# A change to a kernel

A Trainium2 kernel in Tile. Each change is traced through the code before it is run; then its result is given, and at the end why.

## The inputs

From the reference program:

~~~python
kernel_name = 'mk_perceiver_d1_seqx_r4_b6d09a'
~~~

The reference program's inputs, by name, type and shape:

~~~text
x: float32 [1, 128, 512]
ctx_2048: float32 [1, 12544, 512]
L0_xattn_Wq: float32 [512, 2048]
L0_xattn_Wk: float32 [512, 2048]
L0_xattn_Wv: float32 [512, 2048]
L0_xattn_Wo: float32 [2048, 512]
L0_attn_log_decay: float32 [16]
L0_attn_Wq: float32 [512, 512]
L0_attn_Wk: float32 [512, 512]
L0_attn_Wv: float32 [512, 512]
L0_attn_Wo: float32 [512, 512]
L0_attn_Wg1: float32 [512, 32]
L0_attn_Wg2: float32 [32, 512]
L0_attn_norm_w: float32 [512]
L0_ffn_w1: float32 [2048, 512]
L0_ffn_b1: float32 [2048]
L0_ffn_ln_g: float32 [2048]
L0_ffn_ln_b: float32 [2048]
L0_ffn_w2: float32 [512, 2048]
L0_ffn_b2: float32 [512]
~~~

## The kernel

This version passes the check below.

~~~python
from contextlib import ExitStack
import concourse.bass as bass
import concourse.tile as tile
from concourse import bass_isa, mybir
from concourse.masks import make_identity
from concourse._compat import with_exitstack
F32 = mybir.dt.float32
F32R = mybir.dt.float32r
BF16 = mybir.dt.bfloat16
I32 = mybir.dt.int32
AF = mybir.ActivationFunctionType
ALU = mybir.AluOpType
AX = mybir.AxisListType
P = 128
D = 512
NC = D // P
H = 16
HD = 128
LHD = D // H
G = 4
NG = H // G
S = 12544
NP = S // (2 * P)
FF = 2048
NF = FF // P
EPS = 1e-5
MAGIC = 12582912.0
@with_exitstack
def tile_perceiver_layer(
    ctx: ExitStack,
    tc: tile.TileContext,
    x: bass.AP,
    c: bass.AP,
    cT: bass.AP,
    x_wq: bass.AP,
    x_wkT: bass.AP,
    x_wv: bass.AP,
    x_wo: bass.AP,
    log_decay: bass.AP,
    a_wq: bass.AP,
    a_wk: bass.AP,
    a_wv: bass.AP,
    a_wo: bass.AP,
    a_wg1: bass.AP,
    a_wg2: bass.AP,
    a_norm_w: bass.AP,
    w1T: bass.AP,
    b1: bass.AP,
    ln_g: bass.AP,
    ln_b: bass.AP,
    w2T: bass.AP,
    b2: bass.AP,
    out: bass.AP,
):
    nc = tc.nc
    PSUM = bass.MemoryType.PSUM
    const = ctx.enter_context(tc.tile_pool(name="const", bufs=1))
    small = ctx.enter_context(tc.tile_pool(name="small", bufs=8))
    dram = ctx.enter_context(tc.tile_pool(name="dram", bufs=1, space=bass.MemoryType.DRAM))
    x0 = const.tile([P, D], F32, name="x0")
    nc.sync.dma_start(out=x0, in_=x)
    x1 = const.tile([P, D], F32, name="x1")
    m12 = const.tile([P, 2], F32, name="m12")
    ident = const.tile([P, P], F32, name="ident")
    make_identity(nc, ident)
    seq = tc.keep_in_program_order
    left = const.tile([P, 24], F32, name="left")
    edge = ctx.enter_context(tc.tile_pool(name="edge", bufs=1, side="right"))
    right = edge.tile([P, 24], F32, name="right")
    eps_t, eps2, magic = left[:, 0:1], right[:, 0:1], right[:, 1:2]
    nc.vector.memset(eps_t, EPS)
    nc.vector.memset(eps2, EPS * EPS)
    nc.vector.memset(magic, MAGIC)
    zeros = const.tile([P, 512], BF16, name="zeros")
    nc.vector.memset(zeros, 0.0)
    def keep_warm(pool, n):
        pw = pool.tile([P, 512], F32, tag="w", name="pw")
        for _ in range(n):
            seq(nc.tensor.matmul(pw, lhsT=zeros[:, :P], rhs=zeros, start=True, stop=True))
    def col(name):
        return small.tile([P, 1], F32, tag="col_" + name, name=name)
    def row_rsqrt(src, mult=1.0):
        t = small.tile(list(src.shape), F32, tag="rsq", name="rsq")
        nc.scalar.activation(t, src, AF.Sqrt, scale=mult, bias=eps_t)
        r = small.tile(list(src.shape), F32, tag="rsr", name="rsr")
        nc.vector.reciprocal(r, t)
        return r
    def layernorm(dst, src, width):
        n = width // 512
        st = small.tile([P, n, 6], F32, tag="bn", name="bn")
        for i in range(n):
            nc.vector.bn_stats(out=st[:, i, :], in_=src[:, i * 512 : (i + 1) * 512])
        mv = small.tile([P, 2], F32, tag="mv", name="mv")
        nc.vector.bn_aggr(out=mv, in_=st)
        r = row_rsqrt(mv[:, 1:2])
        nc.vector.tensor_scalar(dst, src, mv[:, 0:1], r, ALU.subtract, ALU.mult)
    sc_d = [[dram.tile([P, 2, 1024], F32, name=f"sc{i}_{f}") for f in range(2)] for i in range(NP)]
    S1, S2, S3, S4, A11, A12, A22, A21 = range(8)
    B11, T2, T3, T1, T4, B21, B22 = range(7)
    att = ExitStack()
    mbp = att.enter_context(tc.tile_pool(name="mb", bufs=1))
    iop = att.enter_context(tc.tile_pool(name="io", bufs=3))
    ctp = att.enter_context(tc.tile_pool(name="ct", bufs=2))
    mxp = att.enter_context(tc.tile_pool(name="mx", bufs=1))
    p1x = ExitStack()
    tmp = p1x.enter_context(tc.tile_pool(name="tmp", bufs=1))
    kqx = ExitStack()
    kq1p = ctx.enter_context(tc.tile_pool(name="kq1", bufs=1, side="right"))
    kq0p = kqx.enter_context(tc.tile_pool(name="kq0", bufs=1, side="right"))
    kq = {}
    def right(f, s, n):
        if (f, s) not in kq:
            kq[f, s] = (kq0p, kq1p)[f].tile([P, 2, 2, 512], F32R, name=f"kq{f}_{s}")
        return kq[f, s][:, n, :, :]
    def spare(s, shape):
        return kq1p.tile(shape, F32, name=f"kq1_{s}")
    def in_turn(i, instruction):
        return seq(instruction) if i < 2 else instruction
    def load_ct(i):
        if i == 1:
            raw = spare(B22, [P, 8, 2, P])
        else:
            raw = ctp.tile([P, 8, 2, P], F32, tag="raw", name="ctr", bufs=1)
        nc.sync.dma_start(out=raw[:, A11:, :, :], in_=cT[i])
        return raw
    def sum_ct(raw, i):
        r = lambda s: raw[:, s, :, :]
        in_turn(i, nc.vector.tensor_tensor(r(S1), r(A21), r(A22), ALU.add))
        in_turn(i, nc.vector.tensor_tensor(r(S3), r(A11), r(A21), ALU.subtract))
        in_turn(i, nc.vector.tensor_tensor(r(S2), r(S1), r(A11), ALU.subtract))
        seq(nc.vector.tensor_tensor(r(S4), r(A12), r(S2), ALU.subtract))
    def high_ct(raw, i):
        hi = ctp.tile([P, 7, 2, P], F32R, tag="hi", name="cth")
        in_turn(i, nc.scalar.copy(hi, raw[:, :7, :, :]))
        return hi
    def low_ct(raw, i, hi, lo=None):
        if lo is None:
            lo = ctp.tile([P, 7, 2, P], F32R, tag="lo", name="ctl")
        in_turn(i, nc.vector.tensor_tensor(lo, raw[:, :7, :, :], hi, ALU.subtract))
        return hi, lo
    with tc.tile_pool(name="ps_pro", bufs=2, space=PSUM) as ps_pro:
        def load_w(h2):
            hs = slice(h2 * 256, (h2 + 1) * 256)
            room = {2: B11, 3: B21, 6: T1, 7: T4}
            if h2 in room:
                both = spare(room[h2], [P, 2, 1024])
                wq = both[:, 0, :].rearrange("p (c e) -> p c e", c=NC)
                wk = both[:, 1, :].rearrange("p (h d) -> p h d", h=2)
            else:
                wq = ctp.tile([P, NC, 256], F32, tag="hi", name="wq")
                wk = ctp.tile([P, 2, D], F32, tag="lo", name="wk")
            nc.sync.dma_start(out=wq, in_=x_wq[:, hs].rearrange("(c p) e -> p c e", p=P))
            nc.sync.dma_start(out=wk, in_=x_wkT[hs, :].rearrange("(h p) d -> p h d", p=P))
            return wq, wk
        keep_warm(ps_pro, 9)
        ws = [load_w(h2) for h2 in range(4)]
        raws = [load_ct(0)]
        xn = mxp.tile([P, D], F32, tag="mx1", name="xn")
        layernorm(xn, x0, D)
        warm = const.tile([P, 1], F32, name="warm")
        seq(nc.scalar.activation(warm, x0[:, 0:1], AF.Exp))
        xnT = tmp.tile([P, NC, P], F32, tag="u3", name="xnT")
        pt = ps_pro.tile([P, NC, P], F32, tag="q", name="pt")
        for i in range(NC):
            nc.tensor.transpose(pt[:, i, :], xn[:, i * P : (i + 1) * P], ident)
        nc.vector.tensor_copy(xnT[:, :2, :], pt[:, :2, :])
        nc.scalar.copy(xnT[:, 2:, :], pt[:, 2:, :])
        def project_q(h2):
            pq = ps_pro.tile([P, 2, P], F32, tag="q", name="pq")
            for j in range(2):
                for cc in range(NC):
                    nc.tensor.matmul(
                        pq[:, j, :],
                        lhsT=ws[h2][0][:, cc, j * HD : (j + 1) * HD],
                        rhs=xnT[:, cc, :],
                        start=(cc == 0),
                        stop=(cc == NC - 1),
                    )
            qT = tmp.tile([P, 2, P], F32, tag=("p1", "u2")[h2 % 2], name="qT")
            seq(nc.scalar.mul(qT, pq, HD**-0.5))
            return qT
        def project_k(h2, qT, b):
            pk = ps_pro.tile([P, 2, 2, 256], F32, tag="k", name="pk")
            for cc in range(NC):
                for j in range(2):
                    nc.tensor.matmul(
                        pk[:, cc // 2, cc % 2, j * P : (j + 1) * P],
                        lhsT=ws[h2][1][:, j, cc * P : (cc + 1) * P],
                        rhs=qT[:, j, :],
                        start=True,
                        stop=True,
                    )
            o = h2 % 2 * 256
            for a in range(2):
                seq(nc.scalar.copy(b[h2 // 2 % 2][:, a, :, o : o + 256], pk[:, a, :, :]))
        def put_high(f, s, v):
            in_turn(2 * f, nc.scalar.copy(right(f, s, 0), v))
        def put_low(f, s, v):
            in_turn(2 * f, nc.vector.tensor_tensor(right(f, s, 1), v, right(f, s, 0), ALU.subtract))
        def put(f, s, v):
            put_high(f, s, v)
            put_low(f, s, v)
        def operands(f, b):
            (b11, b21), (b12, b22) = ((t[:, 0, :, :], t[:, 1, :, :]) for t in b)
            t2 = mxp.tile([P, 2, 512], F32, tag=f"mx{f}", name="t2")
            sub = lambda out, x, y: in_turn(2 * f, nc.vector.tensor_tensor(out, x, y, ALU.subtract))
            sums = {
                T1: lambda: sub(b11, b12, b11),
                T2: lambda: sub(t2, b22, b11),
                T3: lambda: sub(b12, b22, b12),
                T4: lambda: sub(b21, b21, t2),
            }
            return sums, {B11: b11, B21: b21, B22: b22, T1: b11, T2: t2, T3: b12, T4: b21}
        def aside(h2):
            if h2 == 2:
                for s in (B11, B21):
                    put_high(0, s, ops[0][1][s])
                for s in (B11, B21):
                    put_low(0, s, ops[0][1][s])
                sum_ct(raws[0], 0)
            elif h2 == 3:
                cts[0] = high_ct(raws[0], 0)
                cts[0] = low_ct(raws[0], 0, cts[0], mbp.tile([P, 7, 2, P], F32R, name="mb"))
                sum_ct(raws[1], 1)
            elif h2 == 4:
                put_high(0, B22, ops[0][1][B22])
                ops[0][0][T1]()
                ops[0][0][T2]()
                put_high(0, T1, ops[0][1][T1])
                ops[0][0][T3]()
            elif h2 == 5:
                put_high(0, T2, ops[0][1][T2])
                put_high(0, T3, ops[0][1][T3])
                put_low(0, B22, ops[0][1][B22])
                put_low(0, T1, ops[0][1][T1])
                ops[0][0][T4]()
            elif h2 == 6:
                put_high(0, T4, ops[0][1][T4])
                cts[1] = high_ct(raws[1], 1)
                for s in (T2, T3, T4):
                    put_low(0, s, ops[0][1][s])
            elif h2 == 7:
                cts[1] = low_ct(raws[1], 1, cts[1])
                put(1, B11, ops[1][1][B11])
        cts, ops = {}, []
        qT = project_q(0)
        for h2 in range(8):
            if h2 < 4:
                if h2 % 2 == 0:
                    ws.append(load_w(4 + h2 // 2))
                elif h2 == 1:
                    raws.append(load_ct(1))
                else:
                    ws += [load_w(6), load_w(7)]
            nxt = project_q(h2 + 1) if h2 + 1 < 8 else None
            aside(h2)
            if h2 % 4 == 0:
                b = [iop.tile([P, 2, 2, 512], F32, tag="io", name="b") for _ in range(2)]
                ops.append(operands(h2 // 4, b))
            project_k(h2, qT, b)
            qT = nxt
    both = mbp.tile([P, 2, 1024], F32, name="mb")
    mb = [both[:, f, :] for f in range(2)]
    mx = [mxp.tile([P, 1024], F32, name=f"mx{f}") for f in range(2)]
    psx = ExitStack()
    ps_s = psx.enter_context(tc.tile_pool(name="ps_s", bufs=8, space=PSUM, reuse_waits="tile"))
    sums, parts_of = ops[1]
    def put_right(s):
        return lambda: put(1, s, parts_of[s])
    beside = [
        sums[T1], sums[T2], put_right(T2), sums[T3], put_right(T3), put_right(T1), put_right(B21), sums[T4],
        put_right(T4), put_right(B22),
    ]
    def more():
        if beside:
            beside.pop(0)()
    def scores(i, f, hi, lo):
        def product(ps, a, b, first):
            n = 0
            for cc in range(2):
                for lt, part in ((lo, 0), (hi, 1), (hi, 0)):
                    nc.tensor.matmul(
                        ps, lhsT=lt[:, a, cc, :], rhs=right(f, b, part)[:, cc, :], start=(first and n == 0), stop=(n == 5),
                        skip_group_check=True,
                    )
                    n += 1
            return ps
        def bank():
            return ps_s.tile([P, 512], F32, tag="s", name="ps")
        so = iop.tile([P, 2, 1024], F32, tag="io", name="so")
        c11, c12, c21, c22 = (so[:, j, b * 512 : (b + 1) * 512] for j in range(2) for b in range(2))
        p1s = tmp.tile([P, 512], F32, tag="p1", name="p1s")
        u2 = tmp.tile([P, 512], F32, tag="u2", name="u2")
        u3 = tmp.tile([P, 512], F32, tag="u3", name="u3")
        p1 = product(bank(), A11, B11, True)
        nc.scalar.copy(p1s, p1)
        p6 = product(bank(), S2, T2, True)
        more()
        nc.vector.tensor_tensor(u2, p6, p1s, ALU.add)
        more()
        p7 = product(bank(), S3, T3, True)
        nc.vector.tensor_tensor(u3, p7, u2, ALU.add)
        more()
        p5 = product(bank(), S1, T1, True)
        nc.vector.tensor_tensor(c22, p5, u3, ALU.add)
        more()
        p4 = product(bank(), A22, T4, True)
        nc.vector.tensor_tensor(c21, p4, u3, ALU.add)
        more()
        late = (i, f) == (NP - 1, 1)
        if i > 0 and not late:
            nc.vector.tensor_tensor(mx[f], mx[f], so[:, 1, :], ALU.max)
        product(p1, A12, B21, False)
        nc.scalar.copy(c11, p1)
        product(p5, S4, B22, False)
        def finish():
            nc.vector.tensor_tensor(c12, p5, u2, ALU.add)
            nc.sync.dma_start(out=sc_d[i][f], in_=so)
            if late:
                more()
                return
            nc.vector.tensor_tensor(mx[f], so[:, 1, :] if i == 0 else mx[f], so[:, 0, :], ALU.max)
        def last_max():
            for j in range(2):
                seq(nc.vector.tensor_tensor(mx[f], mx[f], so[:, j, :], ALU.max))
        return finish, last_max
    def weigh_operand(tag, n):
        return prp.tile([P, 1024], F32R, tag=tag, name=tag, bufs=n)
    def weigh(pu, j, ch, cl, ph, pl, first, last):
        for b in range(2):
            for cc in range(NC):
                cs = slice(cc * P, (cc + 1) * P)
                bs = slice(b * 512, (b + 1) * 512)
                for n, (lt, rt) in enumerate(((cl, ph), (ch, pl), (ch, ph))):
                    seq(
                        nc.tensor.matmul(
                            pu[b][cc], lhsT=lt[:, j, cs], rhs=rt[:, bs], start=(first and n == 0), stop=(last and n == 2)
                        )
                    )
    steps = [(f, i, j) for f in range(2) for i in range(NP) for j in range(2)]
    scs, ctx_raw, ctx_hi, ctx_lo, exps, high, low = {}, {}, {}, {}, {}, {}, {}
    def step(k):
        return steps[k] if k < len(steps) else (None, None, None)
    turn = iter(range(10**6))
    def weight_tile(shape):
        return kq1p.tile(shape, F32, name=f"kq1_{next(turn) % 3 + 4}")
    def load_scores(k):
        f, i, j = step(k)
        if j == 0:
            if (f, i) == (0, 2):
                scs[f, i] = weight_tile([P, 2, 1024])
            else:
                scs[f, i] = iop.tile([P, 2, 1024], F32, tag="io", name="si")
            nc.sync.dma_start(out=scs[f, i], in_=sc_d[i][f])
    def load_ctx(k):
        f, i, j = step(k)
        if j == 0:
            ctx_raw[f, i] = ctp.tile([P, 2, D], F32, tag="raw", name="cr", bufs=1)
            nc.sync.dma_start(out=ctx_raw[f, i], in_=c[i])
    def cut_hi(k):
        f, i, j = step(k)
        if j == 0:
            ctx_hi[f, i] = ctp.tile([P, 2, D], F32R, tag="hi", name="ch")
            seq(nc.scalar.copy(ctx_hi[f, i], ctx_raw[f, i]))
    def cut_lo(k):
        f, i, j = step(k)
        if j == 0:
            ctx_lo[f, i] = ctp.tile([P, 2, D], F32R, tag="lo", name="cl")
            seq(nc.vector.tensor_tensor(ctx_lo[f, i], ctx_raw[f, i], ctx_hi[f, i], ALU.subtract))
    def soften(k):
        f, i, j = step(k)
        if f is not None:
            exps[k] = scs[f, i][:, j, :]
            seq(nc.vector.tensor_tensor(exps[k], exps[k], mb[f], ALU.subtract))
            seq(nc.scalar.activation(exps[k], exps[k], AF.Exp))
    def high_part(k):
        if k < len(steps):
            high[k] = weigh_operand("ph", 3)
            seq(nc.scalar.copy(high[k], exps[k]))
    def low_part(k):
        if k < len(steps):
            low[k] = weigh_operand("pl", 3)
            seq(nc.vector.tensor_tensor(low[k], exps[k], high[k], ALU.subtract))
    def total(k):
        f, i, j = step(k)
        if f is not None:
            if i == 0 and j == 0:
                seq(nc.vector.tensor_copy(lsum[f], exps[k]))
            else:
                seq(nc.vector.tensor_tensor(lsum[f], lsum[f], exps[k], ALU.add))
    units = [(i, f) for f in range(2) for i in range(2)]
    units += [(i, f) for i in range(2, NP - 2) for f in range(2)]
    units += [(i, f) for f in range(2) for i in (NP - 2, NP - 1)]
    for i, f in units:
        if (i, f) == units[-2]:
            load_scores(0)
            load_ctx(0)
        if (i, f) == units[-1]:
            kqx.close()
            prx = ExitStack()
            prp = prx.enter_context(tc.tile_pool(name="pr", bufs=2, side="right", reuse_waits="tile"))
            soften(0)
            cut_hi(0)
            high_part(0)
            soften(1)
            high_part(1)
            beside = [
                lambda: None, lambda: cut_lo(0), lambda: low_part(0), lambda: None,
                lambda: low_part(1), lambda: None,
            ]
        if i + 1 not in cts and i + 1 < NP and i > 0:
            raw = load_ct(i + 1)
        finish, last_max = scores(i, f, *cts[i])
        finish()
        while beside and (i, f) == (1, 0):
            more()
        if i + 1 not in cts and i + 1 < NP and i > 0 and (f == 1 or i == NP - 2):
            sum_ct(raw, i + 1)
            cts[i + 1] = low_ct(raw, i + 1, high_ct(raw, i + 1))
        if (i, f) == (NP - 1, 0):
            nc.gpsimd.partition_all_reduce(mb[0], mx[0], P, bass_isa.ReduceOp.max)
    load_scores(2)
    load_ctx(2)
    psx.close()
    p1x.close()
    keep = ExitStack()
    keepp = keep.enter_context(tc.tile_pool(name="keep", bufs=1, reuse_waits="tile"))
    uT = [keepp.tile([P, NC, 1024], F32, name=f"uT{f}") for f in range(2)]
    lsum = [keepp.tile([P, 1024], F32, name=f"lsum{f}") for f in range(2)]
    rl = mb
    w1q = [kq1p.tile([P, 2, FF], BF16, name=f"kq1_{n}") for n in range(2)]
    w2q = [kq1p.tile([P, 8, D], BF16, name=f"kq1_{n + 2}") for n in range(2)]
    parts = const.tile([P, 2, 8], F32, name="parts")
    staged = {}
    def stage(n, half):
        t = weight_tile([P, 1024])
        if n == 0:
            nc.sync.dma_start(out=t, in_=w1T[half // 2 * P : (half // 2 + 1) * P, half % 2 * 1024 : (half % 2 + 1) * 1024])
        else:
            nc.sync.dma_start(
                out=t.rearrange("p (f d) -> p f d", f=2),
                in_=w2T[half * 256 : (half + 1) * 256, :].rearrange("(f p) d -> p f d", p=P),
            )
        staged[n, half] = t
    def magnitude(n, half):
        seq(
            nc.vector.tensor_reduce(
                parts[:, n, half : half + 1], staged.pop((n, half)), AX.X, ALU.add, apply_absolute_value=True
            )
        )
    def scale():
        part = small.tile([P, 2], F32, tag="part", name="part", bufs=1)
        seq(nc.vector.tensor_reduce(part, parts, AX.X, ALU.add))
        nc.gpsimd.partition_all_reduce(m12, part, P, bass_isa.ReduceOp.add)
    inv = const.tile([P, 2], F32, name="inv")
    def inverse():
        seq(nc.vector.tensor_scalar(m12, m12, 1.0 / (FF * D), EPS, ALU.mult, ALU.max))
        seq(nc.vector.reciprocal(inv, m12))
    def quantize(n, half, part):
        t = staged[n, half]
        if part == 0:
            seq(nc.vector.tensor_scalar(t, t, inv[:, n : n + 1], MAGIC, ALU.mult, ALU.add))
        elif part == 1:
            seq(nc.vector.tensor_scalar(t, t, MAGIC + 1.0, MAGIC - 1.0, ALU.min, ALU.max))
        else:
            if n == 0:
                dst = w1q[half // 4][:, half // 2 % 2, half % 2 * 1024 : (half % 2 + 1) * 1024]
            else:
                dst = w2q[half // 4][:, half % 4 * 2 : half % 4 * 2 + 2, :].rearrange("p f d -> p (f d)")
            seq(nc.vector.tensor_scalar_add(dst, staged.pop((n, half)), -MAGIC))
    def score_tile(shape):
        return iop.tile(shape, F32, tag="io", name="wt")
    def by_cols(w, g, room=weight_tile):
        t = room([P, NC, 512])
        nc.sync.dma_start(out=t, in_=w[:, g * 512 : (g + 1) * 512].rearrange("(c p) e -> p c e", p=P))
        return t
    def by_rows(w, g, room=weight_tile):
        t = room([P, 4, D])
        nc.sync.dma_start(out=t, in_=w[g * 512 : (g + 1) * 512, :].rearrange("(h p) d -> p h d", p=P))
        return t
    wv, wo = {}, {}
    jobs = {}
    def at(k, job, *args):
        jobs.setdefault(k, []).append((job, args))
    chunks = [(n, half) for n in range(2) for half in range(8)]
    for q, (n, half) in enumerate(chunks):
        at(6 + q, stage, n, half)
        at(9 + q, magnitude, n, half)
        at(28 + 3 * q, stage, n, half)
        for part in range(3):
            at(33 + 3 * q + part, quantize, n, half, part)
    at(9 + len(chunks), scale)
    at(12 + len(chunks), inverse)
    def all_over(dst, src, op):
        seq(nc.vector.tensor_copy(src, src))
        nc.gpsimd.partition_all_reduce(dst, src, P, op)
    at(2 * NP - 12, all_over, mb[1], mx[1], bass_isa.ReduceOp.max)
    at(2 * NP + 6, lambda: all_over(rl[0], lsum[0], bass_isa.ReduceOp.add))
    for q in range(8):
        at(2 * NP + 10 + 3 * q, lambda q: seq(nc.vector.reciprocal(rl[0][:, q * P : (q + 1) * P], rl[0][:, q * P : (q + 1) * P])), q)
    at(2 * NP + 40, lambda: wv.update({0: by_cols(x_wv, 0)}))
    at(2 * NP + 44, lambda: wv.update({1: by_cols(x_wv, 1)}))
    at(2 * NP + 48, lambda: wo.update({0: by_rows(x_wo, 0)}))
    at(4 * NP - 4, lambda: wv.update({2: by_cols(x_wv, 2, score_tile)}))
    at(4 * NP - 3, lambda: wo.update({1: by_rows(x_wo, 1, score_tile)}))
    with tc.tile_pool(name="ps_u", bufs=1, space=PSUM, reuse_waits="tile") as ps_u:
        soften(2)
        total(0)
        load_scores(4)
        for k, (f, i, j) in enumerate(steps):
            first, last = i == 0 and j == 0, i == NP - 1 and j == 1
            if first:
                pu = [[None] * NC for _ in range(2)]
                for n in range(-1, 7):
                    pu[n // 4 % 2][n % 4] = ps_u.tile([P, 512], F32, name=f"pu{n % 8}")
            if k > 0 and first:
                for b in range(2):
                    for cc in range(NC):
                        dst = uT[f - 1][:, cc, b * 512 : (b + 1) * 512]
                        if cc % 2 == 0:
                            seq(nc.vector.tensor_copy(dst, old[b][cc]))
                        else:
                            seq(nc.scalar.copy(dst, old[b][cc]))
            high_part(k + 2)
            cut_hi(k + 2)
            soften(k + 3)
            cut_lo(k + 2)
            low_part(k + 2)
            total(k + 1)
            if k == 2:
                last_max()
            load_scores(k + 5)
            load_ctx(k + 4)
            weigh(pu, j, ctx_hi[f, i], ctx_lo[f, i], high.pop(k), low.pop(k), first, last)
            old = pu
            for job, args in jobs.pop(k, ()):
                job(*args)
        for b in range(2):
            for cc in range(NC):
                dst = uT[1][:, cc, b * 512 : (b + 1) * 512]
                if cc % 2 == 0:
                    nc.vector.tensor_copy(dst, old[b][cc])
                else:
                    nc.scalar.copy(dst, old[b][cc])
        nc.gpsimd.partition_all_reduce(rl[1], lsum[1], P, bass_isa.ReduceOp.add)
    prx.close()
    work = ctx.enter_context(tc.tile_pool(name="work", bufs=1, side="right", reuse_waits="tile"))
    def psum(name, bufs):
        return ctx.enter_context(tc.tile_pool(name=name, bufs=bufs, space=PSUM, reuse_waits="tile"))
    ps_w = psum("ps_w", 1)
    ps_m, ps_s, ps_v, ps_t = psum("ps_m", 2), psum("ps_o", 1), psum("ps_v", 2), psum("ps_t", 2)
    po = ps_s.tile([P, 512], F32, tag="s", name="po")
    identb = small.tile([P, P], BF16, tag="identb", name="identb", bufs=1)
    nc.vector.tensor_copy(identb, ident)
    cTs = {}
    def values(g):
        f, b = g // 2, g % 2
        pc = ps_m.tile([P, G, P], F32, tag="m", name="pc")
        for j in range(G):
            for cc in range(NC):
                seq(
                    nc.tensor.matmul(
                        pc[:, j, :],
                        lhsT=wv[g][:, cc, j * HD : (j + 1) * HD],
                        rhs=uT[f][:, cc, b * 512 + j * P : b * 512 + (j + 1) * P],
                        start=(cc == 0),
                        stop=(cc == NC - 1),
                    )
                )
        cTs[g] = work.tile([P, G, P], F32, tag="cT", name="cT", bufs=3)
        seq(
            nc.vector.tensor_tensor(
                cTs[g].rearrange("p a b -> p (a b)"), pc.rearrange("p a b -> p (a b)"),
                rl[f][:, b * 512 : (b + 1) * 512], ALU.mult,
            )
        )
    def outs(g):
        for j in range(G):
            h = g * G + j
            seq(nc.tensor.matmul(po, lhsT=cTs[g][:, j, :], rhs=wo[g][:, j, :], start=(h == 0), stop=(h == H - 1)))
    ld = small.tile([P, H], F32, tag="ld", name="ld", bufs=1)
    nc.sync.dma_start(out=ld, in_=log_decay.partition_broadcast(P))
    values(0)
    wv[3] = by_cols(x_wv, 3)
    for q in range(4):
        qs = slice(q * 256, (q + 1) * 256)
        seq(nc.vector.reciprocal(rl[1][:, qs], rl[1][:, qs]))
    values(1)
    wo[2] = by_rows(x_wo, 2)
    outs(0)
    wo[3] = by_rows(x_wo, 3)
    di = work.tile([P, P], I32, name="di")
    nc.gpsimd.iota(di, pattern=[[1, P]], base=0, channel_multiplier=-1)
    df = work.tile([P, P], F32, name="df")
    nc.vector.tensor_copy(df, di)
    nc.vector.tensor_scalar_max(df, df, 0.0)
    decay = ctp.tile([P, H, P], F32, tag="raw", name="decay", bufs=1)
    for h in range(H):
        nc.scalar.activation(decay[:, h, :], df, AF.Exp, scale=ld[:, h : h + 1])
    nc.gpsimd.affine_select(
        out=decay, in_=decay, pattern=[[0, H], [1, P]], compare_op=ALU.is_ge, fill=0.0, base=0, channel_multiplier=-1
    )
    values(2)
    outs(1)
    values(3)
    a_w = [by_cols(a_wk, 0)]
    outs(2)
    a_w.append(by_cols(a_wq, 0))
    outs(3)
    a_w.append(by_cols(a_wv, 0))
    wg1 = ctp.tile([P, NC, P], F32, tag="hi", name="wg1")
    nc.gpsimd.memset(wg1, 0.0)
    nc.sync.dma_start(out=wg1[:, :, :LHD], in_=a_wg1.rearrange("(c p) k -> p c k", p=P))
    wg2 = ctp.tile([P, D], F32, tag="hi", name="wg2")
    nc.gpsimd.memset(wg2, 0.0)
    nc.sync.dma_start(out=wg2[:LHD, :], in_=a_wg2)
    nwb = ctp.tile([P, 2, D], F32, tag="lo", name="nwb")
    nc.sync.dma_start(out=nwb[:, 0, :], in_=a_norm_w.partition_broadcast(P))
    nc.sync.dma_start(out=nwb[:, 1, :], in_=b2.partition_broadcast(P))
    rows = {}
    for name, ap in (("b1", b1), ("lg", ln_g), ("lb", ln_b)):
        rows[name] = iop.tile([P, FF], F32, tag="io", name="row_" + name)
        nc.sync.dma_start(out=rows[name], in_=ap.partition_broadcast(P))
    late = [keepp.tile([P, 8, 512], F32, name=f"uT{f}") for f in range(2)]
    qd = late[0][:, :4, :].rearrange("p e (r q) -> p e r q", r=4)
    nc.gpsimd.memset(qd, 0.0)
    keep_warm(ps_w, 12)
    nc.vector.tensor_tensor(x1, po, x0, ALU.add)
    def transposed(src, name):
        pt = ps_t.tile([P, NC, P], F32, tag="t", name="pt")
        dst = work.tile([P, NC, P], F32, tag="T", name=name, bufs=2)
        for i in range(NC):
            nc.tensor.transpose(pt[:, i, :], src[:, i * P : (i + 1) * P], ident)
        nc.vector.tensor_copy(dst[:, :2, :], pt[:, :2, :])
        nc.scalar.copy(dst[:, 2:, :], pt[:, 2:, :])
        return dst
    xa = work.tile([P, D], F32, tag="xa", name="xa")
    layernorm(xa, x1, D)
    xaT = transposed(xa, "xaT")
    def project_T(w):
        pp = ps_m.tile([P, NC, P], F32, tag="m", name="pp")
        for e in range(NC):
            for cc in range(NC):
                nc.tensor.matmul(
                    pp[:, e, :],
                    lhsT=w[:, cc, e * P : (e + 1) * P],
                    rhs=xaT[:, cc, :],
                    start=(cc == 0),
                    stop=(cc == NC - 1),
                )
        return pp
    def project(lhsT, w, n):
        pp = ps_v.tile([P, D], F32, tag="v", name="pp")
        for i in range(n):
            nc.tensor.matmul(pp, lhsT=lhsT[:, i, :], rhs=w[:, i, :], start=(i == 0), stop=(i == n - 1))
        return pp
    pq = project_T(a_w[1])
    for r in range(4):
        rr = slice(r * LHD, (r + 1) * LHD)
        nc.scalar.activation(qd[rr, :, r, :], pq[rr, :, :], AF.Silu)
    kT = late[1][:, 0, :].rearrange("p (e q) -> p e q", e=NC)
    nc.scalar.activation(kT, project_T(a_w[0]), AF.Silu)
    a_w.append(by_rows(a_wo, 0))
    v = late[1][:, 1, :]
    nc.scalar.activation(v, project(xaT, a_w[2], NC), AF.Silu)
    pg = ps_m.tile([P, P], F32, tag="m", name="pg")
    for cc in range(NC):
        nc.tensor.matmul(pg, lhsT=wg1[:, cc, :], rhs=xaT[:, cc, :], start=(cc == 0), stop=(cc == NC - 1))
    g1T = work.tile([P, P], F32, tag="g1T", name="g1T")
    nc.vector.tensor_copy(g1T, pg)
    pgate = ps_v.tile([P, D], F32, tag="v", name="pgate")
    nc.tensor.matmul(pgate, lhsT=g1T, rhs=wg2, start=True, stop=True)
    gate = late[1][:, 2, :]
    nc.scalar.activation(gate, pgate, AF.Sigmoid)
    seq(nc.scalar.activation(warm, eps_t, AF.Sqrt))
    po2 = ps_s.tile([P, 512], F32, tag="s", name="po2")
    for e in range(NC):
        psc = ps_m.tile([P, 4, P], F32, tag="m", name="psc")
        nc.tensor.matmul(psc, lhsT=kT[:, e, :], rhs=qd[:, e, :, :], start=True, stop=True)
        sc = late[1][:, 4 + e, :].rearrange("p (r q) -> p r q", r=4)
        nc.vector.tensor_tensor(sc, psc, decay[:, 4 * e : 4 * e + 4, :], ALU.mult)
        for r in range(4):
            cs = slice((4 * e + r) * LHD, (4 * e + r + 1) * LHD)
            nc.tensor.matmul(po2[:, cs], lhsT=sc[:, r, :], rhs=v[:, cs], start=True, stop=True)
    keep_warm(ps_w, 13)
    og = ctp.tile([P, 2, D], F32, tag="lo", name="og")
    nc.vector.tensor_tensor(og[:, 0, :], po2, gate, ALU.mult)
    sq = late[1][:, 3, :]
    nc.scalar.activation(sq, og[:, 0, :], AF.Square)
    nc.vector.tensor_tensor(og[:, 1, :], og[:, 0, :], nwb[:, 0, :], ALU.mult)
    ss = small.tile([P, H], F32, tag="ss", name="ss")
    nc.vector.tensor_reduce(ss, sq.rearrange("p (h e) -> p h e", h=H), AX.X, ALU.add)
    rg = row_rsqrt(ss, 1.0 / LHD)
    ogh = og[:, 1, :].rearrange("p (h e) -> p h e", h=H)
    nc.vector.tensor_tensor(ogh, ogh, rg.unsqueeze(2).broadcast_to([P, H, LHD]), ALU.mult)
    ogT = transposed(og[:, 1, :], "ogT")
    pp = ps_v.tile([P, D], F32, tag="v", name="pp")
    nc.tensor.matmul(pp, lhsT=ident, rhs=x1, start=True, stop=False)
    for i in range(NC):
        nc.tensor.matmul(pp, lhsT=ogT[:, i, :], rhs=a_w[3][:, i, :], start=False, stop=(i == NC - 1))
    keep_warm(ps_w, 26)
    x2 = late[1][:, 4, :]
    def quant_scales(am, c):
        top = col("top")
        seq(nc.vector.tensor_scalar(top, am, c, EPS, ALU.mult, ALU.max))
        s = col("s")
        seq(nc.vector.reciprocal(s, top))
        seq(nc.vector.tensor_scalar(s, s, 127.0, c, ALU.mult, ALU.mult))
        return s, top
    def taken_back(top, m):
        dq = col("dq")
        seq(nc.vector.tensor_scalar(dq, top, m, 1.0 / 127.0, ALU.mult, ALU.mult))
        return dq
    def rounded(dst, y, s, engine):
        if engine is nc.scalar:
            seq(nc.scalar.activation(y, y, AF.Identity, scale=s, bias=magic))
        else:
            seq(nc.vector.tensor_scalar(y, y, s, MAGIC, ALU.mult, ALU.add))
        seq(nc.vector.tensor_scalar(dst, y, -MAGIC, 127.0, ALU.add, ALU.min))
    def transposed_b(src):
        pt = ps_t.tile([P, NC, P], BF16, tag="t", name="ptb")
        for i in range(NC):
            seq(nc.tensor.transpose(pt[:, i, :], src[:, i * P : (i + 1) * P], identb))
        return pt
    def bounded(dst, pt):
        seq(nc.vector.tensor_scalar_max(dst, pt, -128.0))
    st1 = small.tile([P, 1, 6], F32, tag="bn", name="st1")
    seq(nc.vector.bn_stats(out=st1[:, 0, :], in_=pp))
    mv1 = small.tile([P, 2], F32, tag="mv", name="mv1")
    seq(nc.vector.bn_aggr(out=mv1, in_=st1))
    xf = work.tile([P, D], F32, tag="xa", name="xf")
    seq(nc.vector.tensor_scalar(xf, pp, mv1[:, 0:1], None, ALU.subtract))
    c1 = col("c1")
    seq(nc.scalar.activation(c1, mv1[:, 1:2], AF.Sqrt, scale=1.0 + EPS, bias=eps2))
    am1 = col("am")
    seq(nc.vector.tensor_reduce(am1, xf, AX.X, ALU.max, apply_absolute_value=True))
    seq(nc.vector.reciprocal(c1, c1))
    s1, top1 = quant_scales(am1, c1)
    xq = work.tile([P, D], BF16, tag="g1T", name="xq")
    rounded(xq, xf, s1, nc.vector)
    xqT = work.tile([P, NC, P], BF16, tag="xqT", name="xqT")
    ptx = transposed_b(xq)
    dq1 = taken_back(top1, m12[:, 0:1])
    bounded(xqT, ptx)
    seq(nc.vector.tensor_tensor(x2, pp, nwb[:, 1, :], ALU.add))
    hb = late[0][:, 4:, :].rearrange("p a b -> p (a b)")
    st = small.tile([P, 4, 6], F32, tag="bn4", name="st", bufs=1)
    fss = [slice(f * 512, (f + 1) * 512) for f in range(4)]
    for fs in fss:
        ph = ps_m.tile([P, 512], F32, tag="m", name="ph")
        for cc in range(NC):
            nc.tensor.matmul(ph, lhsT=xqT[:, cc, :], rhs=w1q[cc // 2][:, cc % 2, fs], start=(cc == 0), stop=(cc == NC - 1))
        nc.vector.scalar_tensor_tensor(hb[:, fs], ph, dq1, rows["b1"][:, fs], ALU.mult, ALU.add)
        seq(nc.scalar.activation(hb[:, fs], hb[:, fs], AF.Silu))
    for f, fs in enumerate(fss):
        seq(nc.scalar.activation(hb[:, fs], hb[:, fs], AF.Gelu))
        nc.vector.bn_stats(out=st[:, f, :], in_=hb[:, fs])
    keep_warm(ps_w, 74)
    mv = small.tile([P, 2], F32, tag="mv", name="mv")
    nc.vector.bn_aggr(out=mv, in_=st)
    rh = row_rsqrt(mv[:, 1:2])
    sm4 = small.tile([P, 4], F32, tag="sm4", name="sm4", bufs=1)
    am4 = small.tile([P, 4], F32, tag="am4", name="am4", bufs=1)
    junk = late[1][:, 5, :]
    for f, fs in enumerate(fss):
        nc.vector.scalar_tensor_tensor(hb[:, fs], hb[:, fs], mv[:, 0:1], rows["lg"][:, fs], ALU.subtract, ALU.mult)
        nc.vector.scalar_tensor_tensor(hb[:, fs], hb[:, fs], rh, rows["lb"][:, fs], ALU.mult, ALU.add)
        nc.scalar.activation(junk, hb[:, fs], AF.Square, accum_out=sm4[:, f : f + 1])
        nc.vector.tensor_reduce(am4[:, f : f + 1], hb[:, fs], AX.X, ALU.max, apply_absolute_value=True)
    sm2, am2 = col("sm"), col("am")
    seq(nc.vector.tensor_reduce(sm2, sm4, AX.X, ALU.add))
    seq(nc.vector.tensor_reduce(am2, am4, AX.X, ALU.max))
    c2 = col("c2")
    seq(nc.scalar.activation(c2, sm2, AF.Sqrt, scale=1.0 / FF, bias=eps_t))
    seq(nc.vector.reciprocal(c2, c2))
    s2, top2 = quant_scales(am2, c2)
    hq = work.tile([P, FF], BF16, tag="hq", name="hq")
    py = ps_v.tile([P, D], F32, tag="v", name="py")
    hT = [work.tile([P, NC, P], BF16, tag="hT", name="hT", bufs=2) for _ in range(4)]
    def outward(f):
        bounded(hT[f], pts[f])
        for n in range(4 * f, 4 * f + 4):
            seq(
                nc.tensor.matmul(
                    py, lhsT=hT[f][:, n % 4, :], rhs=w2q[n // 8][:, n % 8, :], start=(n == 0), stop=(n == NF - 1)
                )
            )
    pts = []
    for f, fs in enumerate(fss):
        rounded(hq[:, fs], hb[:, fs], s2, nc.scalar if f else nc.vector)
        pts.append(transposed_b(hq[:, fs]))
        if f > 0:
            outward(f - 1)
    dq2 = taken_back(top2, m12[:, 1:2])
    outward(3)
    y = work.tile([P, D], F32, tag="xa", name="y")
    for half in range(2):
        hs = slice(half * 256, (half + 1) * 256)
        seq(nc.vector.scalar_tensor_tensor(y[:, hs], py[:, hs], dq2, x2[:, hs], ALU.mult, ALU.add))
        (nc.sync, nc.scalar)[half].dma_start(out=out[:, hs], in_=y[:, hs])
    keep.close()
    att.close()
def kernel(
    x, ctx_2048, L0_xattn_Wq, L0_xattn_Wk, L0_xattn_Wv, L0_xattn_Wo, L0_attn_log_decay, L0_attn_Wq, L0_attn_Wk,
    L0_attn_Wv, L0_attn_Wo, L0_attn_Wg1, L0_attn_Wg2, L0_attn_norm_w, L0_ffn_w1, L0_ffn_b1, L0_ffn_ln_g,
    L0_ffn_ln_b, L0_ffn_w2, L0_ffn_b2,
):
    import numpy as np
    import concourse.bacc as bacc
    from concourse.bass_utils import run_bass_kernel_spmd
    context = np.asarray(ctx_2048)[0].reshape(NP, P, 2, NC, P)
    given = {
        "x": np.asarray(x)[0],
        "c": context.reshape(NP, P, 2, D),
        "cT": context.transpose(0, 4, 2, 3, 1).reshape(NP, P, 4, 2, P)[:, :, [0, 1, 3, 2]],
        "x_wq": L0_xattn_Wq,
        "x_wkT": np.asarray(L0_xattn_Wk).T,
        "x_wv": L0_xattn_Wv,
        "x_wo": L0_xattn_Wo,
        "log_decay": L0_attn_log_decay,
        "a_wq": L0_attn_Wq,
        "a_wk": L0_attn_Wk,
        "a_wv": L0_attn_Wv,
        "a_wo": L0_attn_Wo,
        "a_wg1": L0_attn_Wg1,
        "a_wg2": L0_attn_Wg2,
        "a_norm_w": L0_attn_norm_w,
        "w1T": np.asarray(L0_ffn_w1).T,
        "b1": L0_ffn_b1,
        "ln_g": L0_ffn_ln_g,
        "ln_b": L0_ffn_ln_b,
        "w2T": np.asarray(L0_ffn_w2).T,
        "b2": L0_ffn_b2,
    }
    nc = bacc.Bacc("TRN2", target_bir_lowering=False, num_devices=1)
    arrays, args = {}, []
    for name, a in given.items():
        a = np.ascontiguousarray(a)
        arrays[f"in_{name}_dram"] = a
        args.append(nc.dram_tensor(f"in_{name}_dram", a.shape, mybir.dt.from_np(a.dtype), kind="ExternalInput").ap())
    args.append(nc.dram_tensor("out_0_dram", (P, D), F32, kind="ExternalOutput").ap())
    with tile.TileContext(nc) as tc:
        tile_perceiver_layer(tc, *args)
    r = run_bass_kernel_spmd(nc, [arrays], core_ids=[0])
    return r.results[0]["out_0_dram"].reshape(1, P, D)
~~~

## The check

Each version is built for the chip and then run in the instruction-level simulator with its race detector on. The run must end, and the outputs must be finite and agree with the reference within bounds. A version can fail by a data race, a semaphore race, a deadlock, NaN or inf, wrong values, a read of memory that it has not written, or a refusal by the build. The simulator fills memory that was never written with NaN and refuses most reads of bytes that still belong to an earlier tile. Tile gives a tile its slot at its first write; tiles of one tag take their slots in the order in which the code first writes them, while other ready work may be reordered; a deadlock over slots is found when the kernel is built.

## Change 1, to the kernel above

~~~diff
--- before.py
+++ after.py
@@ -676,7 +676,9 @@
     po2 = ps_s.tile([P, 512], F32, tag="s", name="po2")
     for e in range(NC):
         psc = ps_m.tile([P, 4, P], F32, tag="m", name="psc")
-        nc.tensor.matmul(psc, lhsT=kT[:, e, :], rhs=qd[:, e, :, :], start=True, stop=True)
+        for r in range(4):
+            rr = slice(r * LHD, (r + 1) * LHD)
+            nc.tensor.matmul(psc[:, r, :], lhsT=kT[rr, e, :], rhs=qd[rr, e, r, :], start=True, stop=True, tile_position=(r * LHD, 0))
         sc = late[1][:, 4 + e, :].rearrange("p (r q) -> p r q", r=4)
         nc.vector.tensor_tensor(sc, psc, decay[:, 4 * e : 4 * e + 4, :], ALU.mult)
         for r in range(4):
~~~

### Trace

1. The diff has one hunk, in the `for e in range(NC)` loop after `po2`. It removes one matmul with K=128 and N=512 that wrote all of `psc`. It adds four matmuls per `e`, each with K=32, M=128 and N=128. They read `kT[rr, e, :]` and `qd[rr, e, r, :]`, and write `psc[:, r, :]` with `tile_position=(r * LHD, 0)`. The buffers touched are `late[1]` row 0 (as `kT`), `late[0]` rows 0 to 3 (as `qd`), and one bank of tag "m" in `ps_m`. No tile, tag or pool is added.

2. Arithmetic: does each slice carry the same product? `qd` is zeroed by `nc.gpsimd.memset(qd, 0.0)`. After that `qd[rr, :, r, :]` is filled by the Silu of `pq[rr, :, :]`, with `rr` = 32r..32r+31. In the old matmul, column block r contracted over 128 rows of which only rows `rr` were nonzero. The new matmul contracts over exactly those rows. At e=0, r=0 it uses partitions 0-31. At e=1, r=2 it uses 64-95. At e=3, r=3 it uses 96-127. The products agree, and the values close.

3. Written bytes: who writes the operands? `nc.scalar.activation(kT, project_T(a_w[0]), AF.Silu)` writes all 128 partitions of `kT`. The four `qd` activations write each block that is now read, under the same names. `psc[:, r, :]` for r=0..3 covers columns 0-127, 128-255, 256-383 and 384-511, so the later `tensor_tensor(sc, psc, ...)` reads nothing unwritten.

4. Operand legality: are the shapes and the position consistent? `lhsT` is [32,128] and `rhs` is [32,128], both F32 with the same start partition 32r. The output is [128,128] F32 from partition 0. The row position must match the SBUF start at 0/32/64/96 and the column position must match the output start, here 0. Both match. N=128 is below 512, and each output stays within one bank.

5. Written bits: each matmul has `start=True`, which clears the bits of the whole bank in all four quadrants. No later matmul into this `psc` accumulates, so clearing the earlier slices' bits does not alter their data. This suspicion closes.

6. Bank sharing: where do the four writes land? `psc` takes P x 4 x P x 4 bytes, which is 2048 bytes per partition and exactly one bank. For r=0 the bytes are 0-511 on partitions 0-127; for r=3 they are 1536-2047 on the same partitions. All four writes hit one bank in all four quadrants. Their row tiles are 0, 32, 64 and 96, so four different row groups of the array drive one bank.

7. Is there something that keeps them apart in time? The Trainium skill's page on TensorE (Part 3) says matmuls on distinct row groups run concurrently, with starts about 4 ns apart. A warm N=128 stream lasts tens of nanoseconds, so r=1 would be writing while r=0 still streams. In-order start and end does not separate the intervals. The skill's page on PSUM says that different row tiles may not access one bank at the same time, that software must synchronise them, and that overlapping writes raise `PSUM_COLLISION`. Disjoint columns do not help, because the conflict is by bank and quadrant.

8. Does Tile add a wait? All four instructions are on `nc.tensor`, so they get queue order only; a pair of row tiles writing one bank is the stated exception to its bank safety. Nothing in the inner loop waits on another engine: the operands `kT` and `qd` are complete before e=0, and the `tensor_tensor` on `psc` comes only after r=3. The four instructions are therefore adjacent on the queue, or at best separated by other ready PE work that nothing requires.

9. Other neighbours: between e=0 and e=1 the "m" tag switches to its second buffer, and e=2 reuses the first only after the VectorE read of e=0. The `po2` matmuls use K=128 over the full array and another bank. `lhsT=sc[:, r, :]` spans all row groups, so it does not run beside a 32-row tile. These places close, leaving the adjacent pairs inside one `e`.

10. Weighing: values, initialisation, slots and operand positions hold. The one fault is the set of unsynchronised writes from row tiles 0, 32, 64 and 96 into the single bank of `psc`, first met at e=0 between r=0 and r=1. The forecast is a PSUM bank conflict between two TensorE writes, reported as a race. The remaining doubt is whether the checker models this collision between row tiles.

Verdict before the run: it fails with a data race (chance of passing: 17 in 100).

### Result

The version failed with a data race.

~~~text
PsumBankConflict: PSUM bank conflict (core 0): PE WRITE(psc_14395) and the earlier PE WRITE(psc_14395) both use PSUM bank 2, partitions 0-31, and nothing orders them: the earlier instruction is PE instruction #9119 and engine PE is only synchronized with PE instructions through #9110. PSUM collision: two Tensor Engine matmuls from different row tiles (stationary operands at SBUF partitions 0 and 32, tiling mode 32x128) write the same PSUM bank quadrant (partitions 0-127 and 0-127) without ordering. The PE array runs different row tiles of one tiling mode concurrently; on trn2 this is NRT error 1004 (PSUM_COLLISION) at 4 or more fp32 columns per matmul and silently wrong sums at 1-2 columns.
Prior Instruction I-14396 :  PE Matmult wait:S[Activation_49]>=807 out=[dt.float32@psc_14395_set:[[512, 128], [1, 128]]] in=[dt.float32@uT0_14301_set:[[4096, 32], [1, 128]], dt.float32@uT1_14302_set:[[4096, 32], [1, 128]]] start_tensor_calc=True stop_tensor_calc=True tile_size=(32, 128) tile_position=(0, 0) 
Current Instruction I-14397 :  PE Matmult out=[dt.float32@psc_14395_set+128:[[512, 128], [1, 128]]] in=[dt.float32@uT0_14301_set+131200:[[4096, 32], [1, 128]], dt.float32@uT1_14302_set+131072:[[4096, 32], [1, 128]]] start_tensor_calc=True stop_tensor_calc=True tile_size=(32, 128) tile_position=(32, 0) 
~~~

## Trying a fix

Steps 6 to 8 found it: #9119 and the next matmul write columns 0-127 and 128-255 of `psc` in bank 2 from row tiles 0 and 32, unordered. Separate live banks, or a completed read between same-bank row tiles, would repair it; one "m" tile per `r` supplies both.

~~~diff
--- before.py
+++ after.py
@@ -676,10 +676,10 @@
     po2 = ps_s.tile([P, 512], F32, tag="s", name="po2")
     for e in range(NC):
-        psc = ps_m.tile([P, 4, P], F32, tag="m", name="psc")
+        sc = late[1][:, 4 + e, :].rearrange("p (r q) -> p r q", r=4)
         for r in range(4):
             rr = slice(r * LHD, (r + 1) * LHD)
-            nc.tensor.matmul(psc[:, r, :], lhsT=kT[rr, e, :], rhs=qd[rr, e, r, :], start=True, stop=True, tile_position=(r * LHD, 0))
-        sc = late[1][:, 4 + e, :].rearrange("p (r q) -> p r q", r=4)
-        nc.vector.tensor_tensor(sc, psc, decay[:, 4 * e : 4 * e + 4, :], ALU.mult)
+            psc = ps_m.tile([P, P], F32, tag="m", name="psc")
+            nc.tensor.matmul(psc, lhsT=kT[rr, e, :], rhs=qd[rr, e, r, :], start=True, stop=True, tile_position=(r * LHD, 0))
+            nc.vector.tensor_tensor(sc[:, r, :], psc, decay[:, 4 * e + r, :], ALU.mult)
         for r in range(4):
             cs = slice((4 * e + r) * LHD, (4 * e + r + 1) * LHD)
~~~

Adjacent row tiles now write the two banks of tag "m". The matmul for r=2 waits for the VectorE read of r=0, which itself waited for that matmul, so same-bank writes are ordered; the same holds across `e`. No bank is added to the full eight, and all four slices of `sc` are written. The remaining risk is an unexpected rule on neighbouring full-array matmuls or a second hidden fault, which looks small. Chance of passing: 90 in 100.

The patched version passed the check.

The run confirms that this version passes; it was not run on a chip. The patch cures the fault: r=0 and r=1 write separate banks, and r=2 waits for the VectorE read of r=0. It gives up four row tiles side by side for at most two, and makes four VectorE multiplies per `e` out of one. The two buffers of tag "v" are another place for two of the four tiles.

## Why change 1 failed

The deciding rule is in the message and in the Trainium skill's page on PSUM: different row tiles may not write one bank quadrant together, disjoint columns included. Before the change, one K=128 matmul filled each `psc`, so no pair of row tiles existed.

A chip would be harmed too: the message and the skill's measurements give error 1004 at 4 or more fp32 columns per matmul, and these have 128. This kernel was not run on a chip.

The trace in hindsight. The forecast was right, and by the true cause. Steps 6 to 8 decided it, and step 10 named the pair that the message prints, r=0 and r=1 at e=0. One clause of step 8 is false as written: "Nothing in the inner loop waits on another engine". The printed I-14396 (e=0, r=0) waits for `S[Activation_49]>=807`. That wait stands before the pair, and I-14397 carries none, so the conclusion that nothing separates the two writes holds.

The open doubt in step 10, whether the checker models a collision between row tiles, is settled: it does. Step 8's remark about other ready PE work falling between the pair stays open, since the message prints a queue number only for the earlier write; it does state that nothing orders the two writes. The trace named no second fault, and the patched version, which keeps the four row tiles per `e`, showed none.

To carry over. When a full-height matmul is split by `tile_position` into row tiles of one tiling mode and their outputs cover the same 32-partition quadrants, check that tiles of different rows write different PSUM banks, or that a wait or an explicit drain orders those that share one, since disjoint columns of one bank and queue order on TensorE do not separate them.
